# A change to a kernel

A Trainium2 kernel in raw Bass. Each change is traced through the code before it is run; then its result is given, and at the end why.

## The inputs

The reference program's inputs, by name, type and shape:

~~~text
x: float32 [12500, 64]
src: int32 [212500]
dst: int32 [212500]
edge_attr_64: float32 [212500, 64]
L0_gnn_W: float32 [64, 128]
L0_gnn_attn_l: float32 [2, 64]
L0_gnn_attn_r: float32 [2, 64]
L0_gnn_bn_gamma: float32 [64]
L0_gnn_bn_beta: float32 [64]
L1_gnn_W1: float32 [64, 64]
L1_gnn_a1s: float32 [64]
L1_gnn_a1d: float32 [64]
L1_gnn_b1: float32 [64]
L1_gnn_W2: float32 [64, 64]
L1_gnn_a2s: float32 [64]
L1_gnn_a2d: float32 [64]
L1_gnn_b2: float32 [64]
L1_gnn_W3: float32 [64, 64]
L1_gnn_a3s: float32 [64]
L1_gnn_a3d: float32 [64]
L1_gnn_b3: float32 [64]
~~~

## The kernel

This version passes the check below. Parts that the changes do not touch are left out, as marked.

~~~python
from contextlib import ExitStack
import concourse.bass as bass
from concourse import mybir
F32 = mybir.dt.float32
I32 = mybir.dt.int32
BF16 = mybir.dt.bfloat16
ALU = mybir.AluOpType
ACT = mybir.ActivationFunctionType
AX = mybir.AxisListType
P = 128
D = 64
ROWS = 125
NB = P
CUTS = 5
Q = 16
CAP = P * Q
GROUP = 4
BANK = 512
CHUNKS = -(-Q // GROUP)
RING = 4
SLOPE = 0.2
EPS = 1e-5
BIG = float(2 ** 80)
ROW = D + 3
INTS = 4
FLOATS = 2
def bcast(ap, axis, count):
    wide = ap.unsqueeze(axis)
    shape = list(wide.shape)
    shape[axis] = count
    return wide.to_broadcast(shape)
def chunk_cols(g):
    return range(g * GROUP, min((g + 1) * GROUP, Q))
class Constants:
    def __init__(self, nc, ctx):
        def sb(name, shape, dt=F32):
            return ctx.enter_context(nc.sbuf_tensor(name, shape, dt))
        self.ident = sb("ident", [P, P])
        self.ones = sb("ones", [P, P])
        self.iota_nodes = sb("iota_nodes", [P, NB])
        self.lag = sb("lag", [P, P])
# ... lines 42 to 47 stand in the diff
    def sem(self, name):
        self.taken.append(self.nc.alloc_semaphore(name=name))
        return self.taken[-1]
# ... lines 51 to 57 left out
def own_steps(eng, chain, base=0):
    count = {}
    def step(ins, signal=None):
        signal, before = (chain, base) if signal is None else (signal, 0)
        count[id(signal)] = count.get(id(signal), 0) + 1
        ins.then_inc(signal, 1)
        eng.wait_ge(signal, before + count[id(signal)])
    step.taken = lambda: count[id(chain)]
    return step
def list_units(nc, con, dst, unit_ints, unit_floats, n_nodes, n_edges, make_nodes):
# ... lines 68 to 72 left out
    SUMS = 5
    assert rows * row_len == n_edges and dst.shape[0] >= groups * CAP
    assert SUMS * (per_part + 1) <= BANK and blocks <= groups <= P and groups < 256
    with ExitStack() as ctx:
        def sb(name, shape, dt=F32):
            return ctx.enter_context(nc.sbuf_tensor(name, shape, dt))
        def ps(name):
            return ctx.enter_context(nc.psum_tensor(name, [P, BANK], F32))
# ... lines 81 to 117 left out
        sem = con.sem
        dst_loaded, stored = sem("dst_loaded"), sem("list_stored")
# ... lines 120 to 125 left out
        with nc.Block() as block:
# ... lines 127 to 260 left out
            def _(te):
# ... lines 262 to 269 left out
                for c in range(per_part + 1):
                    ins = te.matmul(ps_sums[:, SUMS * c:SUMS * (c + 1)],
# ... lines 272 to 277 left out
class LayerNorm:
    def __init__(self, ve, nodes):
        self.ve, self.n, self.step = ve, nodes, own_steps(ve, nodes.chain)
    def parts(self, c):
        n = self.n
        return [t[:, n.cols(c)] for t in n.small]
    def centre(self, c):
        ve, n = self.ve, self.n
        mean, _, _ = self.parts(c)
        x = n.xs[:, n.cols(c), :]
        ve.wait_ge(n.loaded[c], 16)
        self.step(ve.tensor_reduce(mean, x, AX.X, ALU.add))
        self.step(ve.scalar_tensor_tensor(x, bcast(mean, 2, D), -1.0 / D, x, ALU.mult, ALU.add), n.centred)
    def sum(self, c):
        ve, n = self.ve, self.n
        _, var, _ = self.parts(c)
        ve.wait_ge(n.squared, c + 1)
        self.step(ve.tensor_reduce(var, n.sq[:, n.cols(c), :], AX.X, ALU.add), n.summed)
    def scale(self, c):
        ve, n = self.ve, self.n
        _, _, rstd = self.parts(c)
        x = n.xs[:, n.cols(c), :]
        ve.wait_ge(n.rooted, c + 1)
        self.step(ve.reciprocal(rstd, rstd))
        self.step(ve.tensor_tensor(x, x, bcast(rstd, 2, D), ALU.mult), n.scaled)
class FirstNodes:
    def __init__(self, nc, con, ctx, x, attn_l, attn_r, w, table, heads):
        def sb(name, shape, dt=F32):
            return ctx.enter_context(nc.sbuf_tensor(name, shape, dt))
        def ps(name):
            return ctx.enter_context(nc.psum_tensor(name, [P, BANK], F32))
        sem = con.sem
        self.con, self.x, self.attn, self.w, self.table, self.heads = con, x, (attn_l, attn_r), w, table, heads
        self.nb = nb = x.shape[0] // ROWS
        self.chunks = chunks_of(nb)
        self.groups = nb // GROUP
        self.of_chunk = self.groups // self.chunks
        self.width = 2 * heads
        self.xs, self.sq = sb("n0_x", [ROWS, nb, D]), sb("n0_sq", [ROWS, nb, D])
        self.small = [sb(f"n0_small{k}", [ROWS, nb])[:, :] for k in range(3)]
        self.ws, self.wp = sb("n0_w", [P, heads * D]), sb("n0_wp", [P, 2, heads * D])
        self.wa = sb("n0_wa", [P, 2 * heads])
        self.pair_w = sb("n0_pair_w", [P, 4 * heads])
        self.rows_out = sb("n0_rows", [ROWS, nb, D + 2 * heads])
        self.h_t = [sb(f"n0_ht{k}", [2 * D, GROUP // 2 * ROWS]) for k in range(2)]
        self.ps_t, self.ps_o = [ps(f"n0_pt{k}") for k in range(2)], [ps(f"n0_po{k}") for k in range(2)]
        self.loaded = [sem(f"n0_loaded{c}") for c in range(self.chunks)]
        self.w_loaded, self.chain, self.w_made = sem("n0_w_loaded"), sem("n0_chain"), sem("n0_w_made")
        self.centred, self.squared, self.summed, self.rooted, self.scaled = (
            sem("n0_centred"), sem("n0_squared"), sem("n0_summed"), sem("n0_rooted"), sem("n0_scaled"))
        self.turned, self.turned_copied, self.multiplied, self.products_copied, self.stored = (
            sem("n0_turned"), sem("n0_turned_copied"), sem("n0_multiplied"), sem("n0_products_copied"),
            sem("n0_stored"))
        self.rows_copied = sem("n0_rows_copied")
    def cols(self, c):
        width = self.nb // self.chunks
        return slice(c * width, (c + 1) * width)
    def load(self, sp):
        self.load_chunk(sp, 0)
        for half in range(2):
            sp.dma_start(self.ws[half * D:(half + 1) * D, :], self.w).then_inc(self.w_loaded, 16)
        for k, a in enumerate(self.attn):
            sp.dma_start(self.wp[:, k, :], a.rearrange("h d -> (h d)").partition_broadcast(P)
                         ).then_inc(self.w_loaded, 16)
        for c in range(1, self.chunks):
            self.load_chunk(sp, c)
    def load_chunk(self, sp, c):
        sp.dma_start(self.xs[:, self.cols(c), :], self.x.rearrange("(p b) d -> p b d", p=ROWS)[:, self.cols(c), :]
                     ).then_inc(self.loaded[c], 16)
    def store(self, sp, first, last):
        for c in range(first, last):
            sp.wait_ge(self.rows_copied, c + 1)
            sp.wait_ge(self.products_copied, self.of_chunk * (c + 1))
            sp.dma_start(self.table[0:self.x.shape[0], :].rearrange("(p b) d -> p b d", p=ROWS)[:, self.cols(c), :],
                         self.rows_out[:, self.cols(c), :]).then_inc(self.stored, 16)
    def all_stored(self, sp):
        sp.wait_ge(self.stored, 16 * self.chunks)
    def extend(self, ve):
        step = own_steps(ve, self.w_made)
# ... lines 357 to 441 left out
class MiddleNodes:
    def __init__(self, nc, con, ctx, x, gamma, beta, w, a_src, a_dst):
        def sb(name, shape, dt=F32):
            return ctx.enter_context(nc.sbuf_tensor(name, shape, dt))
        self.nc, self.con, self.x = nc, con, x
        self.gamma, self.beta, self.w, self.a_src, self.a_dst = gamma, beta, w, a_src, a_dst
        self.n_nodes = x.shape[0]
        self.nb = self.n_nodes // ROWS
        self.chunks = chunks_of(self.nb)
        self.groups = self.nb // GROUP
        self.x_nodes = sb("mid_x", [ROWS, self.nb, D])
        self.gm, self.bt = sb("mid_gamma", [ROWS, D]), sb("mid_beta", [ROWS, D])
        self.wx = sb("mid_wx", [P, ROW - 1])
        self.a_s, self.a_d = sb("mid_as", [P, D]), sb("mid_ad", [P, D])
    def cols(self, c):
        width = self.nb // self.chunks
        return slice(c * width, (c + 1) * width)
    def load(self, sp, loaded):
        sp.dma_start(self.gm[:, :], self.gamma.partition_broadcast(ROWS)).then_inc(loaded, 16)
        sp.dma_start(self.bt[:, :], self.beta.partition_broadcast(ROWS)).then_inc(loaded, 16)
        for half in range(2):
            sp.dma_start(self.wx[half * D:(half + 1) * D, 0:D], self.w).then_inc(loaded, 16)
        sp.dma_start(self.a_s[:, :], self.a_src.partition_broadcast(P)).then_inc(loaded, 16)
        sp.dma_start(self.a_d[:, :], self.a_dst.partition_broadcast(P)).then_inc(loaded, 16)
        return 6 * 16
    def load_x(self, ac, loaded):
        ac.dma_start(self.x_nodes[:, :, :], self.x.rearrange("(p b) d -> p b d", p=ROWS)).then_inc(loaded, 16)
        return 16
    def run(self, h_rows, x_rows, table):
        nc, con, nb, chunks, groups = self.nc, self.con, self.nb, self.chunks, self.groups
        of_chunk = groups // chunks
        xs = self.x_nodes
        width = ROW - 1
        WIDE = BANK // D
        assert nb // chunks >= 2 * WIDE
        def wide(first, last):
            rest = (last - first) % WIDE
            after = first + WIDE + rest
            middle = [slice(first + WIDE, after)] if rest else []
# ... lines 481 to 483 left out
        with ExitStack() as ctx:
            def sb(name, shape, dt=F32):
                return ctx.enter_context(nc.sbuf_tensor(name, shape, dt))
            def ps(name):
                return ctx.enter_context(nc.psum_tensor(name, [P, BANK], F32))
# ... lines 489 to 658 left out
def heads_layer(nc, con, name, units, src, dst, table, out, middle, edge_attr, attn_l, w_out):
    unit_ints, unit_floats = units
    heads = 2
# ... lines 662 to 664 left out
    PARTS = 3
    PAIRS = Q // 2
    TURN_BANKS = 2
    IN_PSUM = GROUP
    HALVED = (Q - IN_PSUM) // 3
    IOTA_AT = P
    assert HALVED == IN_PSUM
    RESULT_AT, PROJ_AT, CARRY_AT = heads * part, heads * part + NB, heads * part + NB + D
    MAX_AT = BANK // 2
    MAX_IN_AT = Q * PARTS * vals
    assert CARRY_AT + heads * part <= BANK and MAX_IN_AT + heads <= MAX_AT
    with ExitStack() as ctx:
        def sb(tag, shape, dt=F32):
            return ctx.enter_context(nc.sbuf_tensor(f"{name}_{tag}", shape, dt))
        def ps(tag):
            return ctx.enter_context(nc.psum_tensor(f"{name}_{tag}", [P, BANK], F32))
        def sem(tag):
            return con.sem(f"{name}_{tag}")
        def ring(make, tag, *args):
            return [make(f"{tag}{k}", *args) for k in range(RING)]
        def after(h):
            return (h + 1) % RING
        def before(h, by=1):
# ... lines 688 to 691 left out
        idx = ring(sb, "idx", [P, Q], I32)
        dst_ids = ring(sb, "dst_ids", [P, Q], I32)
        rows_in = ring(sb, "rows_in", [P, Q, row])
# ... lines 695 to 700 left out
        mask = sb("mask", [P, Q, NB], BF16)
# ... lines 702 to 723 left out
        w_cols = sb("w_cols", [P, heads * D])
        al = sb("al", [P, heads * D])
        wl = sb("wl", [P, heads])
        pair_w = sb("pair_w", [P, 2 * heads])
# ... lines 728 to 736 left out
        int_loaded, idx_loaded, meta_loaded, own_loaded, gathered, stored, edges_loaded = (
            ring(sem, tag) for tag in ("int_loaded", "idx_loaded", "meta_loaded", "own_loaded",
                                      "gathered", "stored", "edges_loaded"))
# ... lines 740 to 745 stand in the diff
        local_made, onehot_built, turned, onehot_copied, mask_made, unit_used = (
            sem("local_made"), sem("onehot_built"), sem("turned"), sem("onehot_copied"), sem("mask_made"),
            sem("unit_used"))
        pairs_turned, pairs_copied, scored, scores_copied, scores_ready = (
            sem("pairs_turned"), sem("pairs_copied"), sem("scored"), sem("scores_copied"), sem("scores_ready"))
        masked_made, columns_maxed, maxima_turned = (
            sem("masked_made"), sem("columns_maxed"), sem("maxima_turned"))
        split_made, expanded, logits_made, weights_made, rescaled = (
# ... lines 754 to 762 left out
        with nc.Block() as block:
            @block.sync
            def _(sp):
                def node0_of(ints):
                    return sp.value_load(ints[0:1, 0:1], min_val=0, max_val=table.shape[0] - NB)
                def load_window(tile, array, edge0, loaded):
                    window = array[bass.ds(edge0, CAP)]
                    if len(array.shape) == 1:
                        sp.dma_start(tile[:, :], window.rearrange("(p t) -> p t", p=P)).then_inc(loaded, 16)
                    else:
                        sp.dma_start(tile[:, :, :], window.rearrange("(p t) d -> p t d", p=P)).then_inc(loaded, 16)
                def wait_used(sem, value, wait):
                    if wait:
                        wait_apart(sp, sem, value, passed_sp)
# ... lines 777 to 812 left out
                for half in range(2):
                    sp.dma_start(w_cols[half * D:(half + 1) * D, :], w_out).then_inc(w_loaded, 16)
                    sp.dma_start(w_heads[half * D:(half + 1) * D, :], w_out[:, half * D:(half + 1) * D]
                                 ).then_inc(w_loaded, 16)
                sp.dma_start(al[:, :], attn_l.rearrange("h d -> (h d)").partition_broadcast(P)
                             ).then_inc(w_loaded, 16)
# ... lines 819 to 824 stand in the diff
                        store(h - 2, h - 2, 0)
                with sp.Fori(0, last) as i:
                    for h in range(RING):
                        n = sp.snap(RING * i + RING + h)
                        load_unit(n + RING, h, i + 2, True)
                        store(sp.snap(RING * i + RING - 2 + h), before(h, 2), sp.snap(i + 1) if h >= 2 else i)
# ... lines 831 to 836 stand in the diff
                    wait_apart(sp, own_loaded[h], 16 * rounds + 16, passed_sp)
# ... lines 838 to 840 left out
                    wait_apart(sp, stored[h], 16 * rounds + 32, passed_sp)
            @block.gpsimd
            def _(gp):
# ... lines 844 to 848 left out
                with gp.Fori(0, rounds) as i:
                    for h in range(RING):
                        gp.wait_ge(rows_taken[h], i + 1)
                        wait_apart(gp, idx_loaded[h], 16 * i + 16, passed_gp)
# ... lines 853 to 855 left out
            def _(ve):
                rounds = unit_rounds(ve)
                STEPS = 24
                for h in range(RING):
                    ve.sem_inc(rows_taken[h], 1)
                ve.wait_ge(w_loaded, 5 * 16)
                step = own_steps(ve, w_made)
                step(ve.tensor_tensor(al[:, :], al[:, :], w_cols[:, :], ALU.mult))
                step(ve.tensor_reduce(wl[:, :], al[:, :].rearrange("p (h d) -> p h d", h=heads), AX.X, ALU.add))
                step(ve.memset(pair_w[:, :], 0.0))
                step(ve.tensor_copy(pair_w[0:D, 0:heads], wl[0:D, :]))
                step(ve.tensor_copy(pair_w[D:P, heads:2 * heads], wl[D:P, :]))
                step = own_steps(ve, state_set)
                step(ve.memset(acc_in[:, :], 0.0))
                step(ve.memset(rescale[RING - 1][:, :], 1.0))
                step(ve.memset(max_before[:, :], -BIG))
# ... lines 872 to 946 left out
                def edge_logits(n, step):
# ... lines 948 to 951 left out
                    step(ve.scalar_tensor_tensor(logits[:, :, :], logits[:, :, :], SLOPE, logits[:, :, :],
                                                 ALU.mult, ALU.max))
                    step(ve.tensor_tensor(logits[:, :, :], logits[:, :, :], edge_vals[:, :, heads:vals],
                                          ALU.subtract))
                    ve.tensor_scalar(logits[:, :, :], logits[:, :, :], 0.0, None, ALU.min).then_inc(logits_made, 1)
                localize(0, 0)
                build_onehot(0, 0)
                with ve.Fori(0, rounds) as i:
                    for h in range(RING):
                        n = ve.snap(RING * i + h)
                        step = own_steps(ve, chain, ve.snap(n * STEPS))
# ... lines 963 to 965 left out
                        ve.wait_ge(weights_made, n + 1)
# ... lines 967 to 982 left out
            def _(ac):
# ... lines 984 to 1018 left out
                def copy_out(i, h, n):
                    k = before(h, 2)
                    ac.wait_ge(projected, n + 1)
                    ac.wait_ge(stored[k], 16 * i + 16 + 16 * (h >= 2))
                    ac.activation(out_sb[k][:, :], proj_ps, ACT.Copy,
                                  scale=1.0 / heads).then_inc(out_made, 1)
                x_count = middle.load_x(ac, x_loaded)
                ac.sem_inc(weights_made, 1)
                ac.sem_inc(rescaled, 1)
                ac.sem_inc(acc_carried, 2)
                ac.sem_inc(out_made, 1)
                def make_masked(n, hd):
                    for t in range(Q):
                        tile = ps_masked[hd][:, t, :] if t < IN_PSUM else masked[:, hd, t - IN_PSUM, :]
                        ins = ac.activation(tile, mask[:, t, :], ACT.Identity, bias=scores_sum[:, t, hd:hd + 1])
# ... lines 1034 to 1039 left out
                with ac.Fori(0, rounds) as i:
                    for h in range(RING):
# ... lines 1042 to 1055 left out
                        ac.wait_ge(logits_made, n + 1)
                        ac.activation(weights, logits[:, :, :], ACT.Exp).then_inc(weights_made, 1)
                        ac.activation(rescale[h][:, :], rescale[h][:, :], ACT.Exp).then_inc(rescaled, 1)
                for h in range(2):
                    n = ac.snap(RING * rounds + h)
                    if h == 0:
                        carry_sums(n, h)
                    copy_result(n)
                    copy_out(rounds, h, n)
                ac.wait_ge(x_loaded, x_count)
            @block.tensor
            def _(te):
                rounds = unit_rounds(te)
                def turn_pairs(n, k, h):
                    te.wait_ge(edges_loaded[h], 16 * k + 16)
                    if not isinstance(n, int) or n > 0:
                        te.wait_ge(onehot_copied, CHUNKS * n)
                    for j in range(PAIRS):
                        ins = te.transpose(ps_turn[j // GROUP][:, j % GROUP * P:(j % GROUP + 1) * P],
# ... lines 1075 to 1077 left out
                def score_pairs(n):
# ... lines 1079 to 1081 left out
                    for j in range(PAIRS):
                        at = 2 * heads * j
                        ins = te.matmul(ps_scores[:, at:at + 2 * heads], pairs_t[:, j, :], pair_w[:, :])
                    ins.then_inc(scored, 1)
                def turn_onehot(n, h, chunks):
                    te.wait_ge(onehot_built, n + 1)
                    te.wait_ge(pairs_copied, n + 1)
                    for g in chunks:
                        if g >= TURN_BANKS:
                            te.wait_ge(onehot_copied, CHUNKS * n + g - TURN_BANKS + 1)
                        for t in chunk_cols(g):
                            ins = te.transpose(ps_turn[g % TURN_BANKS][0:NB, t % GROUP * P:(t % GROUP + 1) * P],
                                               onehot[h][:, t, :], con.ident[:, :])
                        ins.then_inc(turned, 1)
                def turn_result(n, h):
                    te.wait_ge(out_made, n + 1)
                    wait_apart(te, result_made, n + 1, passed_te)
                    te.matmul(carry_ps, shift_mat[before(h)][:, :], acc[:, :])
                    te.transpose(result_ps, result[:, :], con.ident[0:NB, 0:NB]).then_inc(result_turned, 1)
                def project(n):
                    te.wait_ge(result_copied, n + 1)
                    te.matmul(proj_ps, result_t[:, :], w_heads[:, :]).then_inc(projected, 1)
                def aggregate(n, h):
                    te.wait_ge(out_made, n + 2)
                    te.wait_ge(rows_weighted, n + 1)
                    for t in range(Q):
                        ins = te.matmul(acc_ps, onehot[h][:, t, :], weighted[:, t, :], start=t == 0, stop=t == Q - 1)
                    ins.then_inc(aggregated, 1)
                te.sem_inc(aggregated, 2)
                te.wait_ge(state_set, 10)
                te.wait_ge(w_made, 5)
                turn_pairs(0, 0, 0)
                turn_onehot(0, 0, range(CHUNKS))
                score_pairs(0)
                turn_pairs(1, 0, 1)
                with te.Fori(0, rounds) as i:
                    for h in range(RING):
                        n = te.snap(RING * i + h)
                        turn_onehot(n + 1, after(h), range(0, TURN_BANKS))
# ... lines 1121 to 1123 left out
                        for hd in range(heads):
                            ins = te.transpose(ps_edge[0:NB, MAX_AT + hd * P:MAX_AT + (hd + 1) * P],
# ... lines 1126 to 1144 left out
def plain_layer(nc, con, name, units, src, dst, table, out, bias, residual=None, last_rows=None, next_weights=None):
    unit_ints, unit_floats = units
    part = D + 1
    src_at, dst_at = part, part + 1
# ... lines 1149 to 1154 stand in the diff
    IOTA_AT, MROW_AT, MAX_AT, MAX_IN_AT = 0, P, 2 * P, 3 * P
    PROJ_AT, CARRY_AT = P, P
    with ExitStack() as ctx:
        def sb(tag, shape, dt=F32):
            return ctx.enter_context(nc.sbuf_tensor(f"{name}_{tag}", shape, dt))
        def ps(tag, banks=1):
            return ctx.enter_context(nc.psum_tensor(f"{name}_{tag}", [P, banks * BANK], F32))
        def sem(tag):
            return con.sem(f"{name}_{tag}")
# ... lines 1164 to 1167 left out
        def after(h):
            return (h + 1) % RING
        def before(h, by=1):
# ... lines 1171 to 1174 left out
        idx = ring(sb, "idx", [P, Q], I32)
        dst_ids = ring(sb, "dst_ids", [P, Q], I32)
        rows_all = sb("rows_in", [P, RING, Q, ROW])
        rows_in = [rows_all[:, k, :, :] for k in range(RING)]
# ... lines 1179 to 1182 left out
        mask = two(sb, "mask", [P, Q, NB])
        score_sb = sb("score_sb", [P, THIRD, NB])
        small = sb("small", [P, Q - THIRD, NB])
        prob = two(sb, "prob", [P, Q, NB])
# ... lines 1187 to 1207 left out
        score_ps = ps_score[:, 0:(Q - THIRD) * NB].rearrange("p (t n) -> p t n", n=NB)
        iota, max_row = (ps_max[:, at:at + NB] for at in (IOTA_AT, MROW_AT))
        maxima = ps_max[0:NB, MAX_AT:MAX_AT + P]
        er_row = ps_er[:, 0:NB]
        carried_max = ps_max[0:NB, MAX_IN_AT:MAX_IN_AT + 1]
# ... lines 1213 to 1233 stand in the diff
            last = eng.value_load(con.last_unit[0:1, 0:1], min_val=0, max_val=unit_ints.shape[0] - 2 * RING)
            return eng.snap(last // RING)
        def unit_rounds(eng):
            return eng.snap(last_round(eng) + 1)
        with nc.Block() as block:
            @block.sync
            def _(sp):
                def node0_of(ints):
                    return sp.value_load(ints[0:1, 0:1], min_val=0, max_val=table.shape[0] - NB)
                def load_window(tile, array, edge0, loaded):
                    sp.dma_start(tile[:, :], array[bass.ds(edge0, CAP)].rearrange("(p t) -> p t", p=P)
                                 ).then_inc(loaded, 16)
                def wait_used(sem, value, wait):
# ... lines 1247 to 1253 stand in the diff
                    edge0 = sp.value_load(unit_int[h][0:1, 1:2], min_val=0, max_val=src.shape[0] - CAP)
                    load_edges(u, h, k, wait, node0, edge0)
# ... lines 1256 to 1262 stand in the diff
                    sp.dma_start(unit_par[h][:, :], unit_floats[bass.ds(u, 1), :].to_broadcast([P, FLOATS])
                                 ).then_inc(meta_loaded[h], 16)
                    sp.dma_start(own[h][:, :], table[bass.ds(node0, NB), :]).then_inc(own_loaded[h], 16)
# ... lines 1266 to 1275 left out
                def store(u, h, k):
# ... lines 1277 to 1284 left out
                    wait_apart(sp, stored[before(h)], k16 * k + 2 * k16 + k16 * (h > 0), passed_sp)
                    wait_apart(sp, out_made, u + OFF, passed_sp)
# ... lines 1287 to 1292 stand in the diff
                last = last_round(sp)
                rounds = sp.snap(last + 1)
                sp.dma_start(bias_sb[:, :], bias.partition_broadcast(NB)).then_inc(w_loaded, 16)
# ... lines 1296 to 1324 left out
                if residual is not None:
                    sp.dma_start(out[N_OUT - NB:N_OUT, :], last_rows[NB:2 * NB, :]).then_inc(last_stored, 16)
                    sp.wait_ge(last_stored, 16)
            @block.gpsimd
            def _(gp):
                rounds = unit_rounds(gp)
# ... lines 1331 to 1339 stand in the diff
                        gp.wait_ge(aggregated, n + OFF - RING + 1)
                        wait_apart(gp, idx_loaded[h], 16 * i + 16, passed_gp)
                        for t in range(Q):
                            gather(h, t)
            @block.vector
# ... lines 1345 to 1350 stand in the diff
                step = own_steps(ve, state_set)
# ... lines 1352 to 1396 left out
                def begin_sums(h, n, step):
                    row = self_row[(h - 1) % 2]
                    ve.wait_ge(acc_turned, n + 1)
                    step(ve.tensor_tensor(acc_in[:, :], row[:, :], carried[h % 2], ALU.add))
                def make_shift(k, h):
                    ve.wait_ge(meta_loaded[h], 32 * k + 32)
                    ve.tensor_scalar(shift_mat[h % 2][:, :], con.lag[:, :], unit_par[h][0:NB, 1:2], None, ALU.is_equal)
                def begin(i, h, step):
# ... lines 1405 to 1410 left out
                    step(ve.scalar_tensor_tensor(self_max[:, :], self_max[:, :], SLOPE, self_max[:, :],
                                                 ALU.mult, ALU.max))
                    step(ve.scalar_tensor_tensor(max_before[:, :], self_max[:, :], fresh[:, 0:1], carried_max,
                                                 ALU.mult, ALU.add))
# ... lines 1415 to 1448 stand in the diff
                with ve.Fori(0, rounds) as i:
                    for h in range(RING):
                        n = ve.snap(RING * i + h)
# ... lines 1452 to 1464 left out
            def _(ac):
# ... lines 1466 to 1476 left out
                def copy_out(i, h, n):
                    if residual is None:
                        k = before(h, 2)
                        ac.wait_ge(projected, n + 1)
# ... lines 1481 to 1510 stand in the diff
                    n = ac.snap(RING * rounds + h)
# ... lines 1512 to 1514 left out
            def _(te):
# ... lines 1516 to 1521 left out
                def project(n):
                    if residual is None:
                        te.wait_ge(result_copied, n + 1)
                        te.matmul(ps_proj, result_t[:, :], ext[0][:, :]
                                  ).then_inc(projected, 1)
                def turn_result(n):
                    if residual is None:
                        te.wait_ge(out_made, n + 1)
                        wait_apart(te, result_made, n + 1, passed_te)
                        te.transpose(ps_result, result[:, :], con.ident[0:NB, 0:NB]).then_inc(result_turned, 1)
# ... lines 1532 to 1542 stand in the diff
                te.wait_ge(rows_set, 1)
                te.wait_ge(state_set, 13 if next_weights else 11)
                if next_weights:
                    te.wait_ge(w_made, 4)
                turn_er(0)
                with te.Fori(0, te.snap(RING // 2 * rounds)) as i:
                    for h in range(2):
# ... lines 1550 to 1574 stand in the diff
    groups = -(-n_edges // CAP)
    grid = -(-(blocks * groups + 2 * RING) // P) * P
# ... lines 1577 to 1580 left out
    h_in = dram("h_in", (rows, D + 4))
    h_heads, x_mid, last_rows = dram("h_heads", (rows, D)), dram("x_mid", (rows, D)), dram("last_rows", (3 * NB, D))
    tables = [dram(f"table{k}", (rows, ROW)) for k in range(3)]
    units = unit_ints, unit_floats
    with ExitStack() as ctx:
        con = Constants(nc, ctx)
        con.pads = [t[n_nodes:rows, :] for t in [h_in, x_mid] + tables]
        list_units(nc, con, dst, unit_ints, unit_floats, n_nodes, n_edges,
                   lambda phase: FirstNodes(nc, con, phase, x, attn_l, attn_r, w0, h_in, 2))
        con.end_phase()
        middle = MiddleNodes(nc, con, ctx, x, gamma, beta, w1, a1s, a1d)
        heads_layer(nc, con, "heads", units, src, dst, h_in, h_heads, middle, edge_attr, attn_l, w0)
        con.end_phase()
        middle.run(h_heads, x_mid, tables[0])
        plain = [(b1, (w2, a2s, a2d)), (b2, (w3, a3s, a3d)), (b3, None)]
        for k, (bias, following) in enumerate(plain):
            con.end_phase()
            plain_layer(nc, con, f"plain{k}", units, src, dst, tables[k], tables[k + 1] if following else out,
                        bias, residual=None if following else x_mid, last_rows=last_rows,
# ... lines 1600 to 1619 left out
~~~

## The check

Each version is built for the chip and then run in the instruction-level simulator with its race detector on. The run must end, and the outputs must be finite and agree with the reference within bounds. A version can fail by a data race, a semaphore race, a deadlock, NaN or inf, wrong values, a read of memory that it has not written, or a refusal by the build. The simulator fills memory that was never written with NaN and refuses most reads of bytes that still belong to an earlier tile. The race detector takes semaphore waits and drains, with what follows from them, as order. Queue order serves between TensorE's matmuls and transposes, except in the row-tile case below; on another engine it does not order a compute instruction's write after an earlier compute instruction's read, whatever the distance. It also counts as data races, when nothing orders them, two engines on one PSUM bank and 32-partition quadrant, reads included; two matmuls from different row tiles of one tiling mode into one bank and quadrant; and two Pool instructions in which different Q7 cores both read or both write the same 16 partitions, the cores being counted from each operand's start partition. A wait on an engine's compute instruction covers its earlier compute instructions. Most reads of SBUF or PSUM bytes last written under another tensor's name are refused, padding included.

## Change 1, to the kernel above

~~~diff
--- before.py
+++ after.py
@@ -42,6 +42,7 @@
         self.node_id = sb("node_id", [P, 1])
         self.eps = sb("eps", [P, 1])
         self.last_unit = sb("last_unit", [1, 1], I32)
+        self.first_idx = sb("first_idx", [P, Q], I32)
         self.nc = nc
         self.taken = []
         self.pads = []
@@ -740,6 +741,7 @@
         rows_taken = ring(sem, "rows_taken")
         store_int_loaded = [sem(f"store_int_loaded{k}") for k in range(2)]
         w_loaded, w_made, state_set = sem("w_loaded"), sem("w_made"), sem("state_set")
+        first_loaded = sem("first_loaded")
         middle_loaded, x_loaded = sem("middle_loaded"), sem("x_loaded")
         chain = sem("chain")
         passed_sp, passed_gp, passed_te = sem("passed_sp"), sem("passed_gp"), sem("passed_te")
@@ -819,6 +821,7 @@
                 for h in range(1, RING):
                     load_unit(h, h, 0, False)
                 middle_count = middle.load(sp, middle_loaded)
+                load_window(con.first_idx, src, 0, first_loaded)
                 for h in range(RING):
                     load_unit(RING + h, h, 1, True)
                     if h >= 2:
@@ -831,6 +834,7 @@
                 for h in range(2, RING):
                     store(sp.snap(RING * last + h), h, last)
                 sp.wait_ge(middle_loaded, middle_count)
+                sp.wait_ge(first_loaded, 16)
                 for h in range(RING):
                     wait_apart(sp, idx_loaded[h], 16 * rounds + 16, passed_sp)
                     wait_apart(sp, meta_loaded[h], 32 * rounds + 32, passed_sp)
@@ -1149,6 +1153,8 @@
     out_cols = D if residual is not None else ROW
     OFF = RING
     HALF, REST = Q // 2, 12
+    EARLY = REST
+    PARTS = slice(0, GROUP), slice(GROUP, HALF), slice(HALF, Q)
     THIRD = Q // 4
     STORES = 2 if residual is not None else 1
     N_OUT = out.shape[0]
@@ -1213,21 +1219,22 @@
         sums = [t[0:NB, 0:part] for t in ps_sums]
         carried = [t[0:NB, CARRY_AT:CARRY_AT + part] for t in ps_sums]
         ps_result, ps_proj = ps_out[0:D, 0:NB], ps_out[0:NB, PROJ_AT:PROJ_AT + ROW - 1]
-        int_loaded, idx_loaded, meta_loaded, own_loaded, gathered, stored, res_loaded = (
+        int_loaded, idx_loaded, meta_loaded, own_loaded, gathered, gathered_last, stored, res_loaded = (
             ring(sem, tag) for tag in ("int_loaded", "idx_loaded", "meta_loaded", "own_loaded",
-                                      "gathered", "stored", "res_loaded"))
+                                      "gathered", "gathered_last", "stored", "res_loaded"))
         store_int_loaded = [sem(f"store_int_loaded{k}") for k in range(2)]
         w_loaded, w_made, state_set = sem("w_loaded"), sem("w_made"), sem("state_set")
         chain = sem("chain")
         passed_sp, passed_gp, passed_te = sem("passed_sp"), sem("passed_gp"), sem("passed_te")
         local_made, mask_made, unit_used = sem("local_made"), sem("mask_made"), sem("unit_used")
         er_made, er_turned = sem("er_made"), sem("er_turned")
-        scored, tops_made, shrunk, scores_taken = sem("scored"), sem("tops_made"), sem("shrunk"), sem("scores_taken")
+        scored_early, scored, tops_made, shrunk, scores_taken = (
+            sem("scored_early"), sem("scored"), sem("tops_made"), sem("shrunk"), sem("scores_taken"))
         columns_maxed, maxima_turned = sem("columns_maxed"), sem("maxima_turned")
         max_made, max_turned = sem("max_made"), sem("max_turned")
         logits_made, weights_made, rescaled = sem("logits_made"), sem("weights_made"), sem("rescaled")
         aggregated, acc_turned, acc_carried = sem("aggregated"), sem("acc_turned"), sem("acc_carried")
-        last_stored, rows_set = sem("last_stored"), sem("rows_set")
+        last_stored, rows_set, first_copied = sem("last_stored"), sem("rows_set"), sem("first_copied")
         result_made, result_turned, result_copied, projected, out_made = (
             sem("result_made"), sem("result_turned"), sem("result_copied"), sem("projected"), sem("out_made"))
         def last_round(eng):
@@ -1247,7 +1254,8 @@
                     if wait:
                         wait_apart(sp, sem, value, passed_sp)
                 def load_unit(u, h, k, wait):
-                    wait_used(gathered[h], 16 * Q * k, wait)
+                    wait_used(gathered[h], 16 * EARLY * k, wait)
+                    wait_used(gathered_last[h], 16 * (Q - EARLY) * k, wait)
                     load_int(u, h)
                     wait_apart(sp, int_loaded[h], 16 * k + 16, passed_sp)
                     node0 = node0_of(unit_int[h])
@@ -1256,7 +1264,8 @@
                 def load_int(u, h):
                     sp.dma_start(unit_int[h][:, :], unit_ints[bass.ds(u, 1), :]).then_inc(int_loaded[h], 16)
                 def load_edges(u, h, k, wait, node0, edge0):
-                    load_window(idx[h], src, edge0, idx_loaded[h])
+                    if not isinstance(u, int) or u > 0:
+                        load_window(idx[h], src, edge0, idx_loaded[h])
                     wait_used(local_made, RING * k + h + 1 - RING, wait)
                     load_window(dst_ids[h], dst, edge0, meta_loaded[h])
                     wait_used(unit_used, RING * k + h + 1 - RING, wait)
@@ -1287,6 +1296,7 @@
                     sp.dma_start(out[bass.ds(node0, NB), :], out_sb[h][:, :]).then_inc(stored[h], 16)
                     if residual is not None:
                         sp.dma_start(last_rows[bass.ds(last0, NB), :], out_sb[h][:, :]).then_inc(stored[h], 16)
+                sp.sem_inc(idx_loaded[0], 16)
                 load_edges(0, 0, 0, False, 0, 0)
                 load_int(0, 0)
                 load_store_int(0, 0)
@@ -1331,9 +1341,8 @@
                 def gather(h, t):
                     gp.indirect_dma_start(rows_in[h][:, t, :], None, table[:, :],
                                           bass.IndirectOffsetOnAxis(ap=idx[h][:, t:t + 1], axis=0)
-                                          ).then_inc(gathered[h], 16)
-                gp.memset(rows_in[RING - 1][:, :, :], 0.0).then_inc(rows_set, 1)
-                gp.wait_ge(rows_set, 1)
+                                          ).then_inc(gathered[h] if t < EARLY else gathered_last[h], 16)
+                gp.wait_ge(first_copied, 1)
                 with gp.Fori(0, rounds) as i:
                     for h in range(RING):
                         n = gp.snap(RING * i + h)
@@ -1345,6 +1354,8 @@
             def _(ve):
                 rounds = unit_rounds(ve)
                 STEPS = 17
+                ve.tensor_copy(idx[0][:, :], con.first_idx[:, :]).then_inc(first_copied, 1)
+                ve.memset(rows_in[RING - 1][:, :, :], 0.0).then_inc(rows_set, 1)
                 ve.wait_ge(w_loaded, 4 * 16 if next_weights else 16)
                 if next_weights:
                     make_extended(ve, own_steps(ve, w_made), ext)
@@ -1415,34 +1426,37 @@
                     step(ve.tensor_scalar(row[:, :], own[h][:, 0:part], fresh[:, 0:1], None, ALU.mult))
                     ve.sem_inc(unit_used, 1)
                 def weigh(i, n, h, step):
-                    ve.wait_ge(scored, n + 1)
+                    tile = prob[h % 2]
+                    ve.wait_ge(scored_early, n + 1)
                     step(ve.tensor_tensor(top[:, :, :], score_sb[:, :, :], score_ps[:, 0:THIRD, :], ALU.max))
                     step(ve.tensor_tensor(top[:, :, :], top[:, :, :], score_ps[:, THIRD:2 * THIRD, :], ALU.max))
+                    step(ve.scalar_tensor_tensor(tile[:, 0:THIRD, :], score_sb[:, :, :], SLOPE, score_sb[:, :, :],
+                                                 ALU.mult, ALU.max))
+                    ve.wait_ge(scored, n + 1)
                     ve.tensor_tensor(top[:, :, :], top[:, :, :], score_ps[:, 2 * THIRD:3 * THIRD, :], ALU.max
                                      ).then_inc(tops_made, 1)
                     ve.wait_ge(tops_made, n + 1)
                     step(ve.tensor_tensor(top[:, 0:2, :], top[:, 0:2, :], top[:, 2:4, :], ALU.max))
                     ve.tensor_tensor(column_max[:, :], top[:, 0, :], top[:, 1, :], ALU.max
                                      ).then_inc(columns_maxed, 1)
-                    tile = prob[h % 2]
-                    step(ve.scalar_tensor_tensor(tile[:, 0:THIRD, :], score_sb[:, :, :], SLOPE, score_sb[:, :, :],
-                                                 ALU.mult, ALU.max))
-                    ve.wait_ge(shrunk, n + 1)
-                    ve.tensor_tensor(tile[:, THIRD:Q, :], small[:, :, :], score_ps, ALU.max).then_inc(scores_taken, 1)
-                    begin_sums(h, n, step)
-                    make_shift(i + (h == RING - 1), after(h))
                     ve.wait_ge(maxima_turned, n + 1)
                     step(ve.tensor_reduce(max_unit[:, :], maxima, AX.X, ALU.max))
                     step(ve.scalar_tensor_tensor(max_unit[:, :], max_unit[:, :], SLOPE, max_unit[:, :],
                                                  ALU.mult, ALU.max))
                     ve.tensor_tensor(max_wide[:, :], max_before[:, :].to_broadcast([NB, P]),
                                      max_unit[:, :].to_broadcast([NB, P]), ALU.max).then_inc(max_made, 1)
+                    ve.wait_ge(shrunk, n + 1)
+                    ve.tensor_tensor(tile[:, THIRD:Q, :], small[:, :, :], score_ps, ALU.max).then_inc(scores_taken, 1)
                     ve.wait_ge(max_made, n + 1)
                     step(ve.tensor_tensor(rescale[h][:, :], max_before[:, :], max_wide[:, 0:1], ALU.subtract))
                     ve.wait_ge(max_turned, n + 1)
                     ve.wait_ge(scores_taken, n + 2)
-                    ve.tensor_tensor(tile[:, :, :], tile[:, :, :], bcast(max_row, 1, Q), ALU.subtract
-                                     ).then_inc(logits_made, 1)
+                    for cols in PARTS:
+                        count = cols.stop - cols.start
+                        ve.tensor_tensor(tile[:, cols, :], tile[:, cols, :], bcast(max_row, 1, count), ALU.subtract
+                                         ).then_inc(logits_made, 1)
+                    begin_sums(h, n, step)
+                    make_shift(i + (h == RING - 1), after(h))
                 localize(0, 0)
                 make_shift(0, 0)
                 build_mask(0, 0, step)
@@ -1481,30 +1495,36 @@
                         ac.wait_ge(stored[k], 16 * i + 16 + 16 * (h >= 2))
                         ac.activation(out_sb[k][:, 1:ROW], ps_proj, ACT.Copy
                                       ).then_inc(out_made, 1)
+                def score(h, tiles):
+                    for t in tiles:
+                        ins = ac.activation(score_sb[:, t, :] if t < THIRD else score_ps[:, t - THIRD, :],
+                                            mask[h % 2][:, t, :], ACT.Identity,
+                                            bias=rows_in[h][:, t, src_at:src_at + 1])
+                    return ins
                 if residual is None:
                     ac.sem_inc(out_made, 1)
                     ac.wait_ge(state_set, 13)
                 ac.sem_inc(rescaled, 2)
-                ac.sem_inc(weights_made, 1)
+                ac.sem_inc(weights_made, len(PARTS))
                 ac.sem_inc(scores_taken, 1)
                 widen_er(0, 0, 0)
                 with ac.Fori(0, rounds) as i:
                     for h in range(RING):
                         n = ac.snap(RING * i + h)
                         widen_er(n + 1, i + (h == RING - 1), after(h))
-                        ac.wait_ge(gathered[h], 16 * Q * i + 16 * Q)
                         ac.wait_ge(mask_made, n + 1)
                         ac.wait_ge(scores_taken, n + 1)
-                        for t in range(Q):
-                            ins = ac.activation(score_sb[:, t, :] if t < THIRD else score_ps[:, t - THIRD, :],
-                                                mask[h % 2][:, t, :], ACT.Identity,
-                                                bias=rows_in[h][:, t, src_at:src_at + 1])
-                        ins.then_inc(scored, 1)
+                        ac.wait_ge(gathered[h], 16 * EARLY * i + 16 * EARLY)
+                        score(h, range(0, EARLY)).then_inc(scored_early, 1)
+                        ac.wait_ge(gathered_last[h], 16 * (Q - EARLY) * i + 16 * (Q - EARLY))
+                        score(h, range(EARLY, Q)).then_inc(scored, 1)
                         ac.wait_ge(tops_made, n + 1)
                         ac.activation(small[:, :, :], score_ps, ACT.Copy, scale=SLOPE).then_inc(shrunk, 1)
                         copy_result(n)
-                        ac.wait_ge(logits_made, n + 1)
-                        ac.activation(prob[h % 2][:, :, :], prob[h % 2][:, :, :], ACT.Exp).then_inc(weights_made, 1)
+                        for k, cols in enumerate(PARTS):
+                            ac.wait_ge(logits_made, len(PARTS) * n + k + 1)
+                            ac.activation(prob[h % 2][:, cols, :], prob[h % 2][:, cols, :], ACT.Exp
+                                          ).then_inc(weights_made, 1)
                         ac.activation(rescale[h][:, :], rescale[h][:, :], ACT.Exp).then_inc(rescaled, 1)
                         copy_out(i, h, n)
                 for h in range(2):
@@ -1532,11 +1552,14 @@
                 def turn_sums(n, h):
                     wait_apart(te, result_made, n + 1, passed_te)
                     te.matmul(carried[h % 2], shift_mat[(h - 1) % 2][:, :], acc[:, :]).then_inc(acc_turned, 1)
-                def aggregate(slot, h, cols):
-                    for t in cols:
+                def aggregate(n, slot, h, tiles):
+                    for t in tiles:
+                        for k, cols in enumerate(PARTS):
+                            if t == cols.start:
+                                te.wait_ge(weights_made, len(PARTS) * n + k + 1)
                         rows = rows_all[:, bass.ds(slot, 1), t, 0:part].rearrange("p s d -> p (s d)")
                         ins = te.matmul(sums[h % 2], prob[h % 2][:, t, :], rows, start=t == 0, stop=t == Q - 1)
-                    if Q - 1 in cols:
+                    if Q - 1 in tiles:
                         ins.then_inc(aggregated, 1)
                 te.sem_inc(aggregated, OFF - 1)
                 te.sem_inc(result_turned, 1)
@@ -1550,25 +1573,25 @@
                         n = te.snap(2 * i + h)
                         slot = te.snap((n + RING - 1) % RING)
                         turn_er(n + 1)
-                        te.wait_ge(weights_made, n + 1)
-                        aggregate(slot, h - 1, range(0, HALF))
+                        aggregate(n, slot, h - 1, range(0, HALF))
                         turn_sums(n, h)
                         turn_result(n)
                         te.wait_ge(columns_maxed, n + 1)
                         te.transpose(maxima, column_max[:, :], con.ident[:, :]).then_inc(maxima_turned, 1)
-                        aggregate(slot, h - 1, range(HALF, REST))
+                        aggregate(n, slot, h - 1, range(HALF, REST))
                         te.wait_ge(max_made, n + 1)
                         te.matmul(carried_max, shift_mat[(h + 1) % 2][:, :], max_wide[:, 0:1])
                         te.transpose(max_row, max_wide[:, :], con.ident[0:NB, 0:NB]).then_inc(max_turned, 1)
                         project(n)
-                        aggregate(slot, h - 1, range(REST, Q))
+                        aggregate(n, slot, h - 1, range(REST, Q))
                 n = te.snap(RING * rounds)
                 turn_sums(n, 0)
-                te.wait_ge(weights_made, n + 1)
-                aggregate(RING - 1, 1, range(Q))
-                for k in range(2):
-                    turn_result(te.snap(n + k))
-                    project(te.snap(n + k))
+                turn_result(n)
+                aggregate(n, RING - 1, 1, range(0, HALF))
+                project(n)
+                aggregate(n, RING - 1, 1, range(HALF, Q))
+                turn_result(te.snap(n + 1))
+                project(te.snap(n + 1))
 def graph_network(nc, n_nodes, n_edges, x, src, dst, edge_attr, w0, attn_l, attn_r, gamma, beta, w1, a1s,
                   a1d, b1, w2, a2s, a2d, b2, w3, a3s, a3d, b3, out):
     blocks = -(-n_nodes // NB)
~~~

### Trace

1. The diff, hunk by hunk.
- Constants: new `first_idx` [P, Q] I32, 64 bytes per partition.
- heads_layer: new semaphore `first_loaded`, a DMA of `src` window 0 into `con.first_idx`, and a wait for 16 at the end.
- plain_layer: `EARLY` = 12 and `PARTS` = 0:4, 4:8, 8:16. Six new semaphores come from the `gathered_last` ring, `scored_early` and `first_copied`.
- sp: `load_unit` waits on two gather semaphores, unit 0's idx load is skipped, and `sp.sem_inc(idx_loaded[0], 16)` is added.
- gp: the memset of `rows_in[3]` is gone; a wait on `first_copied` stands there.
- ve: a copy into `idx[0]`, the memset of `rows_in[3]`, and a reordered `weigh` whose `begin_sums` and `make_shift` now come last.
- ac: split scoring and split Exp. te: `aggregate` waits per part, and the tail is reordered.

2. Who writes `first_idx`? The heads sync queue does, and `sp.wait_ge(first_loaded, 16)` meets it before the phase ends. In plain, ve copies it to `idx[0]`, and gp waits for `first_copied` before any gather. The int32 copy is exact for these indices. sp reloads `idx[0]` only as unit 4, after `gathered[0]` >= 192 and `gathered_last[0]` >= 64, so both DMA reads and, through gp, the copy are covered. 12 + 4 = 16 gathers per unit, so the counts agree. `idx_loaded[0]` stands at 16 for round 0 and 32 for round 1. This closes.

3. Can a gather into `rows_in[3]` overtake the memset now on ve? At n=3 gp waits `aggregated` >= 3+4-4+1 = 4. te adds 3 itself, and the fourth comes from iteration 0's aggregate, after `te.wait_ge(rows_set, 1)`. Slots 0 to 2 are not memset. Closed by that wait.

4. Early scores. `scored_early` covers t = 0..11: `score_sb` for 0..3, PSUM bank 0 of `score_ps` for 4..7, bank 1 for 8..11. ve reads only these before `scored`, while ac writes t = 12..15 in bank 2. The banks are disjoint. ac reads `score_ps` for `small` after `tops_made`, and ve reads it again only after `shrunk`.

5. May ve write `prob[h % 2]` before `scored`? te last reads that buffer in iteration n-1, for unit n-2. te needs `result_made` n+1 before iteration n's maxima, which `weigh(n)` awaits, so result n precedes `weigh(n)` on ve. The tail pairs result N+1 with aggregate N, hence result n with aggregate n-1, and ve cannot form it without that aggregate. The exact wait is left out, but the order is implied.

6. Part counts. ac adds 3 to `weights_made`; unit n's parts bring 3n+4, 3n+5 and 3n+6. te iteration m waits for 3m+1 at t=0, 3m+2 at t=4 and 3m+3 at t=8. For m=0 the initial 3 suffices; for m=1 the first wait is 4, which is unit 0's first part. For the last, m=N, it is 3N+1, unit N-1's first part. `logits_made` runs 3n+1..3n+3. The counts agree.

7. What does moving `make_shift` do? ve writes `shift_mat[(h+1) % 2]` for unit n+1. te in iteration n, after `max_made`, runs `te.matmul(carried_max, shift_mat[(h + 1) % 2][:, :], max_wide[:, 0:1])`, then increments `max_turned`. In the old order `make_shift` preceded `max_made`. Now ve first does `ve.wait_ge(max_turned, n + 1)`, then the logits, then `make_shift`. At n=0 te reads `shift_mat[1]` while only `make_shift(0, 0)` has run, which fills `shift_mat[0]`. `turn_sums(0, 0)` in the passing code already reads `shift_mat[1]`, so it holds an initial value. At n=1 te reads `shift_mat[0]`, holding unit 0's shift instead of unit 2's. In general the shift of n-1 is used for n+1. The matrix is ordered but stale, so `carried_max` and `max_before` no longer match the carried sums wherever the shifts differ. That gives finite wrong values on every schedule.

8. What does moving `begin_sums` do? It reads `carried[h % 2]`, columns of `ps_sums[h % 2]`. At n=0 that is PSUM tensor 0, now read after all three increments of `logits_made`. te iteration 1 calls `aggregate(n, slot, h-1, ...)` with h-1 = 0, and writes `sums[0]`, the same bank and the same partitions 0..127. Its first matmul waits for `weights_made` 4, which follows only from ac's first Exp, and that from the first logits part. Formerly that chain covered `begin_sums`; now it does not.

9. Does another te wait cover that read? Iteration 0's remaining waits are on `max_made` and `result_copied`, and iteration 1 starts with `turn_er(2)`. The body of `turn_er` is left out. `widen_er(2)` runs on ac after its Exps and `copy_out`, and none of the printed lines there waits on `begin_sums(0)`. A wait on a mask of unit 1 could cover it only if that mask is built after `weigh(0)`. The mask is double-buffered, which fits building it while ac scores, before `weigh`. On the printed lines nothing orders ve's read before te's write. The Trainium skill's page on PSUM says that a TensorE write and a VectorE read of one bank and quadrant at once is a collision even at different columns; the detector counts it as a race.

10. Other places. `ps_max`: between `columns_maxed` and `maxima_turned`, and between `max_made` and `max_turned`, ve now touches only `ps_score` and SBUF, so it is clean. The tail's `turn_result(n)` before the last aggregate mirrors the loop. `first_idx` adds 64 bytes, so no sum is needed.

11. Weighing. Two faults come from one move. The stale shift is certain but shows only when outputs are compared, at the end. The unordered pair on `ps_sums` arises at iteration 1 of the first plain layer and would stop the run earlier, unless the unseen wait in `turn_er` closes it. The forecast is a data race on the sums bank, with wrong values as the next candidate.

Verdict before the run: it fails with a data race (chance of passing: 4 in 100).

### Result

The version failed with a data race.

~~~text
PsumBankConflict: PSUM bank conflict (core 0): PE WRITE(plain0_ps_sums0) and the earlier DVE READ(plain0_ps_sums0) both use PSUM bank 5, partitions 0-31, and nothing orders them: the earlier instruction is DVE instruction #3953 and engine PE is only synchronized with DVE instructions through #3952.
Prior Instruction I-5346 : DVE TensorTensor wait:S[plain0_acc_turned]>=R[DVE_tmp_5256] out=[dt.float32@plain0_acc_in_set:[[65, 128], [1, 65]]] in=[dt.float32@plain0_self_row1_set:[[65, 128], [1, 65]], dt.float32@plain0_ps_sums0_set+128:[[512, 128], [1, 65]]] op=AluOpType.add  update:S[plain0_chain]++1
Current Instruction I-6178 :  PE Matmult out=[dt.float32@plain0_ps_sums0_set:[[512, 128], [1, 65]]] in=[dt.float32@plain0_rows_in_set:R[PE_tmp_6176][[4288, 128], [1, 65]], dt.float32@plain0_prob0_set:[[2048, 128], [1, 128]]] start_tensor_calc=True stop_tensor_calc=False tile_size=(128, 128) tile_position=(0, 0) 
~~~

## Trying a fix

Steps 8 and 9 found this: DVE #3953 is the `begin_sums` add reading `plain0_ps_sums0`, PE I-6178 the next `sums[0]` matmul, ordered only through #3952. Step 7's stale `make_shift` comes from the same move. Both calls must complete before `max_made`, with `make_shift` still after `acc_turned`.

~~~diff
--- before.py
+++ after.py
@@ -1440,4 +1440,6 @@
                     ve.tensor_tensor(column_max[:, :], top[:, 0, :], top[:, 1, :], ALU.max
                                      ).then_inc(columns_maxed, 1)
+                    begin_sums(h, n, step)
+                    make_shift(i + (h == RING - 1), after(h))
                     ve.wait_ge(maxima_turned, n + 1)
                     step(ve.tensor_reduce(max_unit[:, :], maxima, AX.X, ALU.max))
@@ -1456,6 +1458,4 @@
                         ve.tensor_tensor(tile[:, cols, :], tile[:, cols, :], bcast(max_row, 1, count), ALU.subtract
                                          ).then_inc(logits_made, 1)
-                    begin_sums(h, n, step)
-                    make_shift(i + (h == RING - 1), after(h))
                 localize(0, 0)
                 make_shift(0, 0)
~~~

The pair again precedes `max_made`, so `te` reads the new shift, and the sums read is complete before any logits part releases the next aggregate. `begin_sums` waits for `acc_turned`, which `te` raises before it needs `columns_maxed`, so no new circular wait appears; the step count is unchanged. The early scores, the split Exp and the reordered tail remain untested, and left-out lines could still hold a second race there. A pass is more likely than not. Chance of passing: 84 in 100.

The patched version passed the check.

The pass confirms that the pair now precedes the next aggregate. It does not separate the two calls, and the patched version was not run on a chip. The patch cures the fault, giving up the late place behind the logits. "Both calls must complete before `max_made`" is true of `make_shift`. `begin_sums` may also stand after `max_made`, ahead of the logits loop.

## Why change 1 failed

The rule is in the check: two engines on one PSUM bank and quadrant need an order, reads included. Before the change `begin_sums` stood ahead of the logits, so the weights wait implied its read. The Trainium skill's PSUM page agrees, disjoint columns included. Results on a chip can be wrong if the two overlap in time; whether they would was not tried.

The trace in hindsight. Steps 8 and 9 decided it: the weights wait reaches only the logits, and no printed wait reaches `begin_sums`.

Step 9 is false in "Iteration 0's remaining waits are on `max_made` and `result_copied`": `aggregate` over `range(HALF, REST)` also waits at t = 8 for `weights_made` 3, met by the initial increment of 3, so the finding stands.

The result settles the doubt over the left-out `turn_er`: it does not cover the read. Step 5 rested on left-out `result_made` lines, and step 9 on the body of `turn_er` and a guess about the mask.

Step 7's second fault, the stale `shift_mat` in the `carried_max` matmul, follows from the code, but no run showed it alone. The patched version lacks it, since `make_shift` again precedes `max_made`.

To carry over. When a PSUM read or a matrix build is moved later on an engine, check every semaphore increment it now follows: another engine's next write to that bank, or its read of that matrix, may have relied on that increment to cover it.
